# A change to a kernel

A Trainium2 kernel in Tile for eight cores. Each change is traced through the code before it is run; then its result is given, and at the end why.

## The inputs

From the reference program:

~~~python
kernel_name = 'mk_prb_d1_jaxref_r8_2f543c'
~~~

The reference program's inputs, by name, type and shape, before any split over the cores:

~~~text
L0_attn_hidden_states: bfloat16 [4, 512, 256]
L0_attn_Wq: bfloat16 [256, 4096]
L0_attn_Wk: bfloat16 [256, 512]
L0_attn_Wv: bfloat16 [256, 512]
L0_attn_Wo: bfloat16 [4096, 256]
L0_attn_q_norm_w: bfloat16 [128]
L0_attn_k_norm_w: bfloat16 [128]
L0_ffn_w_gating: bfloat16 [2, 256, 1024]
L0_ffn_w_linear: bfloat16 [1024, 256]
~~~

## The kernel

This version passes the check below.

~~~python
from contextlib import ExitStack
import ml_dtypes
import numpy as np
import concourse.tile as tile
from concourse import bass, mybir
BF = mybir.dt.bfloat16
F32 = mybir.dt.float32
U16 = mybir.dt.uint16
I32 = mybir.dt.int32
ALU = mybir.AluOpType
ACTF = mybir.ActivationFunctionType
ET = mybir.EngineType
P = 128
NT = 4
EPS_LN = 1e-5
EPS_RMS = 1e-6
GROUP = [list(range(8))]
LAG = 3
def input_shard_spec():
    b = ("core_a", "core_b")
    return {
        "L0_attn_hidden_states": (b, None, None),
        "L0_attn_Wq": (None, "hbm"),
        "L0_attn_Wk": (None, "hbm"),
        "L0_attn_Wv": (None, "hbm"),
        "L0_attn_Wo": ("hbm", None),
        "L0_ffn_w_gating": (None, None, "hbm"),
        "L0_ffn_w_linear": ("hbm", None),
    }
def _rope():
    inv = (1.0 / 1000000.0 ** (np.arange(0, 128, 2, dtype=np.float32) / 128)).astype(np.float32)
    f = np.outer(np.arange(512, dtype=np.float32), inv).astype(np.float32)
    e = np.concatenate([f, f], -1).T
    s = np.sin(e)
    s[:64] *= -1
    return np.ascontiguousarray(np.stack([np.cos(e), s], 1).astype(ml_dtypes.bfloat16))
def kernel(tc: tile.TileContext, ins: dict, outs: list) -> None:
    nc = tc.nc
    out = outs[0]
    hid = ins["L0_attn_hidden_states"]
    V, S, G, T, SP = nc.vector, nc.scalar, nc.gpsimd, nc.tensor, nc.sync
    with ExitStack() as ctx:
        cst = ctx.enter_context(tc.tile_pool(name="cst", bufs=1))
        wk = ctx.enter_context(tc.tile_pool(name="wk", bufs=2))
        psQ = ctx.enter_context(tc.tile_pool(name="psQ", bufs=2, space=bass.MemoryType.PSUM))
        psB = ctx.enter_context(tc.tile_pool(name="psB", bufs=1, space=bass.MemoryType.PSUM))
        psS = ctx.enter_context(tc.tile_pool(name="psS", bufs=2, space=bass.MemoryType.PSUM))
        psO = ctx.enter_context(tc.tile_pool(name="psO", bufs=1, space=bass.MemoryType.PSUM))
        psT = ctx.enter_context(tc.tile_pool(name="psT", bufs=1, space=bass.MemoryType.PSUM))
        def c(shape, dt, name):
            return cst.tile(shape, dt, name=name)
        x_sb = c([P, NT, 256], BF, "x_sb")
        wk_sb = c([P, 2, 256], BF, "wk_sb")
        wv_sb = c([P, 2, 256], BF, "wv_sb")
        rp = c([P, 2, 512], BF, "rp")
        wrow = c([1, 2, 256], BF, "wrow")
        one = c([1, 1], BF, "one")
        wq_sb = c([P, 2, 2048], BF, "wq_sb")
        wg_sb = c([P, 4, 512], BF, "wg_sb")
        wl_sb = c([P, 4, 256], BF, "wl_sb")
        wo_sb = c([P, 16, 256], BF, "wo_sb")
        ident = c([P, P], BF, "ident")
        swp = c([P, P], BF, "swp")
        inv128 = c([P, 1], BF, "inv128")
        wf = c([P, 4], F32, "wf")
        epsc = c([P, 2], F32, "epsc")
        tabs = [c([P, 2, 512], BF, "tab0"), c([P, 2, 512], BF, "tab1")]
        xn32 = c([P, NT, 256], F32, "xn32")
        xnb = c([P, NT, 256], BF, "xnb")
        xm = c([P, NT, 256], BF, "xm")
        xq = c([P, NT, 256], BF, "xq")
        xT = c([P, 2, 512], BF, "xT")
        xqT = c([P, 2, 512], BF, "xqT")
        kf = c([P, 2, 512], BF, "kf")
        rk = c([P, 2, 4], F32, "rk")
        v1 = c([P, NT, 2, 130], BF, "v1")
        wgq = c([P, 4, 512], BF, "wgq")
        wgm = c([P, 4, 512], BF, "wgm")
        wlq = c([P, 1024], BF, "wlq")
        wlm = c([P, 1024], BF, "wlm")
        gl = c([P, 4, 512], BF, "gl")
        ab = c([P, 4, 512], BF, "ab")
        am = c([P, 4, 512], BF, "am")
        act = c([P, 4, 512], BF, "act")
        oT = c([P, 16, 512], BF, "oT")
        recs = c([P, 16, 4], F32, "recs")
        mines = {qt: c([P, 256], BF, f"mine{qt}") for qt in range(NT)}
        recvs = {qt: c([P, 8, 256], BF, f"recv{qt}") for qt in range(NT)}
        rope = nc.inline_tensor(_rope(), name="rope_table")
        def v3(a):
            return a.rearrange("p (j n) -> p j n", j=4)
        units = [dict(kind="k", g=g) for g in range(2)]
        for qt in range(NT - 1, -1, -1):
            for u4 in range(4):
                units.append(dict(kind="q", qt=qt, u4=u4, g=u4 // 2))
        NU = len(units)
        def get(i):
            return units[i] if 0 <= i < NU else None
        def pe_proj(u):
            ps = u["ps"] = psQ.tile([P, 512], F32, name="qps", tag="qps")
            if u["kind"] == "k":
                for k in range(2):
                    T.matmul(ps[:], wk_sb[:, k, u["g"] * P : (u["g"] + 1) * P], xT[:, k, :], start=(k == 0), stop=(k == 1))
            else:
                qt = u["qt"]
                for j in range(4):
                    h = u["u4"] * 4 + j
                    for k in range(2):
                        T.matmul(ps[:, j * P : (j + 1) * P], wq_sb[:, k, h * P : (h + 1) * P], xT[:, k, qt * P : (qt + 1) * P], start=(k == 0), stop=(k == 1))
        def act_evac(u):
            u["qb"] = wk.tile([P, 512], BF, name="qb", bufs=5)
            u["sq"] = wk.tile([P, 512], BF, name="sq", bufs=3)
            u["qs"] = wk.tile([P, 512], BF, name="qs", bufs=5)
            S.copy(out=u["qb"][:], in_=u["ps"][:])
            if u["kind"] == "q":
                S.activation(out=u["sq"][:], in_=u["ps"][:], func=ACTF.Square)
            else:
                G.tensor_tensor(out=u["sq"][:], in0=u["qb"][:], in1=u["qb"][:], op=ALU.mult)
            if u.get("pe_swap"):
                return
            SP.dma_start(out=u["qs"][0:64, :], in_=u["qb"][64:128, :])
            SP.dma_start(out=u["qs"][64:128, :], in_=u["qb"][0:64, :])
        def tab_of(u, i):
            if u["kind"] == "k":
                return v3(tabs[1][:, i, :])
            return tabs[0][:, i, u["qt"] * P : (u["qt"] + 1) * P].unsqueeze(1).to_broadcast([P, 4, P])
        def pe_swap(u):
            u["qs"] = psS.tile([P, 512], F32, name="qsp", tag="s")
            T.matmul(u["qs"][:], swp[:], u["qb"][:], start=True, stop=True)
        def pe_ssq(u):
            pool, tag = (psB, "ss") if u["kind"] == "q" else (psT, "tp")
            u["ss"] = pool.tile([P, 512], F32, name="ss" + u["kind"], tag=tag)
            for j in range(4):
                T.matmul(u["ss"][:, j : j + 1], u["sq"][:, j * P : (j + 1) * P], inv128[:], start=True, stop=True)
        def act_rsqrt(u):
            ln = wk.tile([P, 4], F32, name="ln")
            S.activation(out=ln[:], in_=u["ss"][:, 0:4], func=ACTF.Ln, bias=epsc[:, 0:1])
            if u["kind"] == "k":
                dst = rk[:, u["g"], :]
            else:
                u["rq"] = wk.tile([P, 4], BF, name="rq")
                dst = u["rq"][:]
            S.activation(out=dst, in_=ln[:], func=ACTF.Exp, scale=-0.5)
        def pe_bcast(u):
            for j in range(4):
                T.matmul(u["ss"][:, j * P : (j + 1) * P], u["rq"][:, j : j + 1].to_broadcast([P, P]), ident[:], start=True, stop=True)
        def dve_t(u):
            u["t"] = wk.tile([P, 512], BF, name="rt", bufs=4)
            V.tensor_tensor(out=v3(u["t"][:]), in0=v3(u["qb"][:]), in1=tab_of(u, 0), op=ALU.mult)
        def pool_u(u, eng=None):
            u["u"] = wk.tile([P, 512], BF, name="ru", bufs=3)
            (eng or G).tensor_tensor(out=v3(u["u"][:]), in0=v3(u["qs"][:]), in1=tab_of(u, 1), op=ALU.mult)
        def dve_fin(u):
            if u["kind"] == "k":
                V.tensor_tensor(out=kf[:, u["g"], :], in0=u["t"][:], in1=u["u"][:], op=ALU.add)
                return
            V.tensor_tensor(out=u["t"][:], in0=u["t"][:], in1=u["u"][:], op=ALU.add)
            u["qf"] = wk.tile([P, 512], BF, name="qf", bufs=3)
            V.tensor_tensor(out=u["qf"][:], in0=u["t"][:], in1=u["ss"][:], op=ALU.mult)
        def pe_s(u, kt):
            s = psS.tile([P, 512], F32, name="s", tag="s")
            u.setdefault("s", {})[kt] = s
            T.matmul(s[:], kf[:, u["g"], kt * P : (kt + 1) * P], u["qf"][:], start=True, stop=True)
        def act_exp(u, kt):
            pt = wk.tile([P, 512], BF, name=f"pt{kt}", tag=f"pt{kt}", bufs=3)
            u.setdefault("pt", {})[kt] = pt
            S.activation(out=pt[:], in_=u["s"][kt][:], func=ACTF.Exp, scale=rk[:, u["g"], kt : kt + 1])
        def pool_mask(u):
            pt = u["pt"][u["qt"]]
            G.affine_select(out=pt[:], in_=pt[:], compare_op=ALU.is_ge, fill=0.0, base=0, pattern=[[0, 4], [1, P]], channel_multiplier=-1)
        def pe_pv(u, b):
            if b == 0:
                u["o"] = psO.tile([P, 2, 512], F32, name="o", tag="o")
            qt = u["qt"]
            kts = kt_order(qt)[1:] + [qt]
            for j in (2 * b, 2 * b + 1):
                for i, kt in enumerate(kts):
                    T.matmul(u["o"][:, b, (j % 2) * 129 : (j % 2) * 129 + 129], u["pt"][kt][:, j * P : (j + 1) * P], v1[:, kt, u["g"], 0:129], start=(i == 0), stop=(i == qt))
        def kt_order(qt):
            return [qt] + list(range(qt))
        def dve_norm(u):
            ov = u["o"][:, :, 0:258].rearrange("p b (j e) -> p b j e", j=2)
            rec = recs[:, u["qt"] * 4 + u["u4"], :].rearrange("p (b j o) -> p b j o", b=2, o=1)
            V.reciprocal(out=rec, in_=ov[:, :, :, 128:129])
            u["on"] = wk.tile([P, 512], BF, name="on", bufs=3)
            V.tensor_tensor(out=u["on"][:].rearrange("p (b j d) -> p b j d", b=2, j=2), in0=ov[:, :, :, 0:128], in1=rec.to_broadcast([P, 2, 2, 128]), op=ALU.mult)
        def pe_tr(u):
            u["tp"] = psT.tile([P, 4, P], BF, name="tpo", tag="tp")
            for j in range(4):
                T.transpose(u["tp"][:, j, :], u["on"][:, j * P : (j + 1) * P], ident[:])
        def dve_ot(u):
            V.tensor_copy(out=oT[:, u["u4"] * 4 : u["u4"] * 4 + 4, u["qt"] * P : (u["qt"] + 1) * P], in_=u["tp"][:])
        def y_out(qt):
            y = psT.tile([P, 256], F32, name="y", tag="tp")
            for m in range(4):
                T.matmul(y[:], act[:, m, qt * P : (qt + 1) * P], wlq[:, m * 256 : (m + 1) * 256], start=(m == 0), stop=False)
            for h in range(16):
                T.matmul(y[:], oT[:, h, qt * P : (qt + 1) * P], wo_sb[:, h, :], start=False, stop=(h == 15))
            V.scalar_tensor_tensor(out=mines[qt][:], in0=x_sb[:, qt, :], scalar=0.5, in1=y[:], op0=ALU.mult, op1=ALU.add)
        def e4m3_m(m, src):
            V.tensor_scalar(m.bitcast(U16), src.bitcast(U16), 0x7F80, None, ALU.bitwise_and)
            V.tensor_scalar(m, m, 2.0**-6, 24.0, ALU.max, ALU.mult)
        def e4m3_r(dst, src, m):
            V.tensor_tensor(out=dst, in0=src, in1=m, op=ALU.add)
            V.tensor_tensor(out=dst, in0=dst, in1=m, op=ALU.subtract)
        def quant(dst, src, m):
            e4m3_m(m, src)
            e4m3_r(dst, src, m)
        def quant_x(t):
            e4m3_m(xm[:, t, :], xnb[:, t, :])
            e4m3_r(xq[:, t, :], xn32[:, t, :], xm[:, t, :])
        def xq_tr(t):
            tp = psT.tile([P, 2, P], BF, name="tpx", tag="tp")
            for k in range(2):
                T.transpose(tp[:, k, :], xq[:, t, k * P : (k + 1) * P], ident[:])
            V.tensor_copy(out=xqT[:, :, t * P : (t + 1) * P], in_=tp[:])
        def ffn():
            S.preload_act_table_set("gelu_apprx_tanh_and_others")
            for mp in range(2):
                up = psO.tile([P, 2, 512], F32, name="up", tag="o")
                gps = []
                for mm in range(2):
                    m = mp * 2 + mm
                    gp = psS.tile([P, 512], F32, name="gp", tag="s")
                    for k in range(2):
                        T.matmul(gp[:], wgq[:, k, m * P : (m + 1) * P], xqT[:, k, :], start=(k == 0), stop=(k == 1))
                    S.activation(out=gl[:, m, :], in_=gp[:], func=ACTF.Gelu_apprx_tanh)
                for mm in range(2):
                    m = mp * 2 + mm
                    for k in range(2):
                        T.matmul(up[:, mm, :], wgq[:, 2 + k, m * P : (m + 1) * P], xqT[:, k, :], start=(k == 0), stop=(k == 1))
                    V.tensor_tensor(out=ab[:, m, :], in0=gl[:, m, :], in1=up[:, mm, :], op=ALU.mult)
            S.preload_act_table_set("natural_log_exp_and_others")
        with tc.manual_schedule(engines={ET.PE, ET.Activation, ET.DVE, ET.Pool, ET.SP}):
            xv = hid[0].rearrange("(t p) f -> p t f", p=P)
            wqv = ins["L0_attn_Wq"][:, :].rearrange("(c p) n -> p c n", p=P)
            SP.dma_start(out=x_sb[:, 0:2, :], in_=xv[:, 0:2, :])
            S.dma_start(out=x_sb[:, 2:4, :], in_=xv[:, 2:4, :])
            SP.dma_start(out=wk_sb[:], in_=ins["L0_attn_Wk"][:, :].rearrange("(c p) n -> p c n", p=P))
            for i, nm in enumerate(("L0_attn_q_norm_w", "L0_attn_k_norm_w")):
                w = ins[nm][:].rearrange("(o r d) -> o r d", o=1, r=1).to_broadcast([1, 2, P])
                S.dma_start(out=wrow[:, i, :].rearrange("o (r d) -> o r d", r=2), in_=w)
            S.preload_act_table_set("natural_log_exp_and_others")
            SP.dma_start(out=rp[:], in_=rope[:, :, :])
            for u4 in range(4):
                SP.dma_start(out=wq_sb[:, :, u4 * 512 : (u4 + 1) * 512], in_=wqv[:, :, u4 * 512 : (u4 + 1) * 512])
                if u4 == 0:
                    SP.dma_start(out=wv_sb[:], in_=ins["L0_attn_Wv"][:, :].rearrange("(c p) n -> p c n", p=P))
                if u4 == 1:
                    SP.dma_start(out=wg_sb[:], in_=ins["L0_ffn_w_gating"][:, :, :].rearrange("g (c p) n -> p (g c) n", p=P))
            V.memset(epsc[:, 0:1], EPS_RMS)
            V.memset(epsc[:, 1:2], EPS_LN)
            V.memset(one[:], 1.0)
            G.memset(ident[:], 0.0)
            G.affine_select(out=ident[:], in_=ident[:], compare_op=ALU.not_equal, fill=1.0, base=0, pattern=[[-1, P]], channel_multiplier=1)
            G.memset(inv128[:], 1.0 / 128.0)
            G.memset(v1[:, :, :, 128:130], 1.0)
            G.dma_start(out=wl_sb[:], in_=ins["L0_ffn_w_linear"][:, :].rearrange("(c p) n -> p c n", p=P))
            G.dma_start(out=wo_sb[:], in_=ins["L0_attn_Wo"][:, :].rearrange("(h p) n -> p h n", p=P))
            V.tensor_copy(out=swp[:, 0:64], in_=ident[:, 64:128])
            V.tensor_copy(out=swp[:, 64:128], in_=ident[:, 0:64])
            mv = c([P, NT, 2], F32, "mv")
            rs = c([P, NT], F32, "rs")
            rl = c([P, NT], F32, "rl")
            nmr = c([P, NT], F32, "nmr")
            sts = [wk.tile([P, 6], F32, name="st", bufs=4) for t in range(NT)]
            for t in range(NT):
                V.bn_stats(out=sts[t][:], in_=x_sb[:, t, :])
            for t in range(NT):
                V.bn_aggr(out=mv[:, t, :], in_=sts[t][:])
            S.activation(out=rl[:], in_=mv[:, :, 1], func=ACTF.Ln, bias=epsc[:, 1:2])
            S.activation(out=rs[:], in_=rl[:], func=ACTF.Exp, scale=-0.5)
            wps = psT.tile([P, 512], F32, name="wps", tag="tp")
            for i in range(2):
                for j in range(2):
                    T.matmul(wps[:, 2 * i + j : 2 * i + j + 1], wrow[:, i, 64 * j : 64 * j + P], one[:], start=True, stop=True)
            V.tensor_copy(out=wf[:, 0:2], in_=wps[:, 0:2])
            V.tensor_scalar(wf[:, 2:4], wps[:, 2:4], 128.0**-0.5, None, ALU.mult)
            V.scalar_tensor_tensor(out=nmr[:], in0=mv[:, :, 0], scalar=-1.0, in1=rs[:], op0=ALU.mult, op1=ALU.mult)
            for t in range(NT):
                V.tensor_scalar(xnb[:, t, :], x_sb[:, t, :], rs[:, t : t + 1], nmr[:, t : t + 1], ALU.mult, ALU.add)
            for j in range(2):
                S.activation(out=tabs[1][:, j, :], in_=rp[:, j, :], func=ACTF.Copy, scale=wf[:, 2 + j : 3 + j])
                G.tensor_scalar(tabs[0][:, j, :], rp[:, j, :], wf[:, j : j + 1], None, ALU.mult)
            for t, (pool, tag) in enumerate(((psT, "tp"), (psS, "s"), (psS, "s"), (psB, "ss"))):
                tp = pool.tile([P, 2, P], BF, name="tpx", tag=tag)
                for k in range(2):
                    T.transpose(tp[:, k, :], xnb[:, t, k * P : (k + 1) * P], ident[:])
                if t % 2 == 0:
                    V.tensor_copy(out=xT[:, :, t * P : (t + 1) * P], in_=tp[:])
                else:
                    S.copy(out=xT[:, :, t * P : (t + 1) * P], in_=tp[:])
            K0, K1, Q0, Q1, Q2 = units[:5]
            K0["pe_swap"] = Q0["pe_swap"] = True
            pe_proj(K0)
            pe_proj(Q0)
            act_evac(K0)
            act_evac(Q0)
            pe_swap(K0)
            dve_t(K0)
            pool_u(K0, V)
            dve_fin(K0)
            pe_proj(Q1)
            pe_swap(Q0)
            pe_ssq(Q0)
            act_rsqrt(Q0)
            dve_t(Q0)
            pool_u(Q0, V)
            pe_bcast(Q0)
            dve_fin(Q0)
            pe_ssq(K0)
            act_rsqrt(K0)
            act_evac(Q1)
            dve_t(Q1)
            vp = psO.tile([P, 2, 512], F32, name="vp", tag="o")
            for kt in range(4):
                for k in range(2):
                    T.matmul(vp[:, kt // 2, (kt % 2) * 256 : (kt % 2) * 256 + 256], xT[:, k, kt * P : (kt + 1) * P], wv_sb[:, k, :], start=(k == 0), stop=(k == 1))
            pe_proj(K1)
            pe_ssq(Q1)
            pe_proj(Q2)
            act_evac(K1)
            act_evac(Q2)
            for half in range(2):
                V.tensor_copy(out=v1[:, half * 2 : half * 2 + 2, :, 0:128], in_=vp[:, half, :].rearrange("p (t g d) -> p t g d", t=2, g=2))
            dve_t(K1)
            dve_t(Q2)
            def k1_rest():
                pool_u(K1, V)
                dve_fin(K1)
            def xn_f32(t):
                G.tensor_scalar(xn32[:, t, :], x_sb[:, t, :], rs[:, t : t + 1], nmr[:, t : t + 1], ALU.mult, ALU.add)
            bg = {}
            bg[0] = [k1_rest]
            bg[1] = [lambda: quant(wgq[:, 0, :], wg_sb[:, 0, :], wgm[:, 0, :])]
            bg[2] = [lambda: quant(wgq[:, 1, :], wg_sb[:, 1, :], wgm[:, 1, :])]
            bg[3] = [lambda: quant(wgq[:, 2, :], wg_sb[:, 2, :], wgm[:, 2, :])]
            bg[4] = [lambda: quant(wgq[:, 3, :], wg_sb[:, 3, :], wgm[:, 3, :])]
            bg[5] = [lambda t=t: quant_x(t) for t in range(2)]
            bg[6] = [lambda t=t: quant_x(t) for t in range(2, 4)]
            bg[8] = [lambda m=m: quant(act[:, m, :], ab[:, m, :], am[:, m, :]) for m in range(2)]
            bg[9] = [lambda m=m: quant(act[:, m, :], ab[:, m, :], am[:, m, :]) for m in range(2, 4)]
            bg[10] = [lambda: quant(wlq[:], wl_sb[:].rearrange("p a n -> p (a n)"), wlm[:])]
            xq_at = 6
            ffn_at = 7
            y_at = {10: 3, 11: 2, 13: 1, 17: 0}
            NQ = NU - 2
            for n in range(NQ + 3):
                u = get(n + 2) if n < NQ else None
                uA = get(n + 2 + LAG) if n + 2 + LAG < NU else None
                uR = get(n + 4) if n + 4 < NU else None
                uB = get(n + 3) if n + 3 < NU else None
                uD = get(n + 1) if n + 1 >= 2 and n + 1 < NU else None
                uE = get(n) if n >= 2 and n < NU else None
                if uB:
                    act_rsqrt(uB)
                    pool_u(uB)
                kts = kt_order(u["qt"]) if u else []
                for kt in kts[:2]:
                    pe_s(u, kt)
                    act_exp(u, kt)
                    if kt == u["qt"]:
                        pool_mask(u)
                if n < 4:
                    xn_f32(n)
                if uA:
                    pe_proj(uA)
                    act_evac(uA)
                if uE:
                    pe_tr(uE)
                    dve_ot(uE)
                if n == 0:
                    pe_ssq(K1)
                    act_rsqrt(K1)
                if uB:
                    pe_bcast(uB)
                    dve_fin(uB)
                if uA:
                    dve_t(uA)
                for kt in kts[2:3]:
                    pe_s(u, kt)
                    act_exp(u, kt)
                for f in bg.get(n, []):
                    f()
                if uD:
                    pe_pv(uD, 0)
                for kt in kts[3:]:
                    pe_s(u, kt)
                    act_exp(u, kt)
                if uD:
                    pe_pv(uD, 1)
                    dve_norm(uD)
                if uR:
                    pe_ssq(uR)
                if n == xq_at:
                    for t in range(NT):
                        xq_tr(t)
                if n == ffn_at:
                    ffn()
                if n in y_at:
                    y_out(y_at[n])
        order = [3, 2, 1, 0]
        with tc.collective(replica_groups=GROUP, shared_outs=[recvs[q][:] for q in order], sems=4) as cc:
            for i, qt in enumerate(order):
                cc.remote_dma_broadcast_einops(recvs[qt][:], mines[qt][:], remote_sem=cc.sems[i], repeat="R p f -> S p R f")
            for i, qt in enumerate(order):
                cc.wait_inc(cc.sems[i], 16, acquire=[recvs[qt][:]])
        for qt in order:
            rv = recvs[qt][:].rearrange("p (b two) f -> p b two f", two=2)
            fin = wk.tile([P, 4, 256], BF, name="fin")
            V.tensor_tensor(out=fin[:], in0=rv[:, :, 0, :], in1=rv[:, :, 1, :], op=ALU.add)
            SP.dma_start(out=out[:, qt * P : (qt + 1) * P, :].rearrange("b p f -> p b f"), in_=fin[:])
~~~

## The check

Each version is built for the chip and then run in the instruction-level simulator with its race detector on. The run must end, and the outputs must be finite and agree with the reference within bounds. A version can fail by a data race, a semaphore race, a deadlock, NaN or inf, wrong values, a read of memory that it has not written, or a refusal by the build. The simulator fills memory that was never written with NaN and refuses most reads of bytes that still belong to an earlier tile. Tile gives a tile its slot at its first write; tiles of one tag take their slots in the order in which the code first writes them, while other ready work may be reordered; a deadlock over slots is found when the kernel is built.

## Change 1, to the kernel above

~~~diff
--- before.py
+++ after.py
@@ -209,27 +209,28 @@
         def quant_x(t):
             e4m3_m(xm[:, t, :], xnb[:, t, :])
             e4m3_r(xq[:, t, :], xn32[:, t, :], xm[:, t, :])
-        def xq_tr(t):
-            tp = psT.tile([P, 2, P], BF, name="tpx", tag="tp")
-            for k in range(2):
-                T.transpose(tp[:, k, :], xq[:, t, k * P : (k + 1) * P], ident[:])
-            V.tensor_copy(out=xqT[:, :, t * P : (t + 1) * P], in_=tp[:])
+        def xq_tr():
+            tp = psT.tile([P, NT, 2, P], BF, name="tpq", tag="tp")
+            for t in range(NT):
+                for k in range(2):
+                    T.transpose(tp[:, t, k, :], xq[:, t, k * P : (k + 1) * P], ident[:])
+            V.tensor_copy(out=xqT[:].rearrange("p k (t q) -> p t k q", t=NT), in_=tp[:])
         def ffn():
             S.preload_act_table_set("gelu_apprx_tanh_and_others")
+            go = psO.tile([P, 2, 512], F32, name="go", tag="o")
             for mp in range(2):
-                up = psO.tile([P, 2, 512], F32, name="up", tag="o")
-                gps = []
                 for mm in range(2):
                     m = mp * 2 + mm
-                    gp = psS.tile([P, 512], F32, name="gp", tag="s")
+                    gp = psS.tile([P, 512], F32, name="gp", tag="s")[:] if mp == 0 else go[:, mm, :]
                     for k in range(2):
-                        T.matmul(gp[:], wgq[:, k, m * P : (m + 1) * P], xqT[:, k, :], start=(k == 0), stop=(k == 1))
-                    S.activation(out=gl[:, m, :], in_=gp[:], func=ACTF.Gelu_apprx_tanh)
+                        T.matmul(gp, wgq[:, k, m * P : (m + 1) * P], xqT[:, k, :], start=(k == 0), stop=(k == 1))
+                    S.activation(out=gl[:, m, :], in_=gp, func=ACTF.Gelu_apprx_tanh)
                 for mm in range(2):
                     m = mp * 2 + mm
+                    up = psQ.tile([P, 512], F32, name="up", tag="qps")
                     for k in range(2):
-                        T.matmul(up[:, mm, :], wgq[:, 2 + k, m * P : (m + 1) * P], xqT[:, k, :], start=(k == 0), stop=(k == 1))
-                    V.tensor_tensor(out=ab[:, m, :], in0=gl[:, m, :], in1=up[:, mm, :], op=ALU.mult)
+                        T.matmul(up[:], wgq[:, 2 + k, m * P : (m + 1) * P], xqT[:, k, :], start=(k == 0), stop=(k == 1))
+                    V.tensor_tensor(out=ab[:, m, :], in0=gl[:, m, :], in1=up[:], op=ALU.mult)
             S.preload_act_table_set("natural_log_exp_and_others")
         with tc.manual_schedule(engines={ET.PE, ET.Activation, ET.DVE, ET.Pool, ET.SP}):
             xv = hid[0].rearrange("(t p) f -> p t f", p=P)
@@ -332,18 +333,16 @@
                 G.tensor_scalar(xn32[:, t, :], x_sb[:, t, :], rs[:, t : t + 1], nmr[:, t : t + 1], ALU.mult, ALU.add)
             bg = {}
             bg[0] = [k1_rest]
-            bg[1] = [lambda: quant(wgq[:, 0, :], wg_sb[:, 0, :], wgm[:, 0, :])]
-            bg[2] = [lambda: quant(wgq[:, 1, :], wg_sb[:, 1, :], wgm[:, 1, :])]
-            bg[3] = [lambda: quant(wgq[:, 2, :], wg_sb[:, 2, :], wgm[:, 2, :])]
-            bg[4] = [lambda: quant(wgq[:, 3, :], wg_sb[:, 3, :], wgm[:, 3, :])]
-            bg[5] = [lambda t=t: quant_x(t) for t in range(2)]
-            bg[6] = [lambda t=t: quant_x(t) for t in range(2, 4)]
-            bg[8] = [lambda m=m: quant(act[:, m, :], ab[:, m, :], am[:, m, :]) for m in range(2)]
-            bg[9] = [lambda m=m: quant(act[:, m, :], ab[:, m, :], am[:, m, :]) for m in range(2, 4)]
-            bg[10] = [lambda: quant(wlq[:], wl_sb[:].rearrange("p a n -> p (a n)"), wlm[:])]
-            xq_at = 6
+            for i in range(4):
+                bg.setdefault(1 + i, []).insert(0, lambda t=i: quant_x(t))
+                bg[2 + i] = bg.get(2 + i, []) + [lambda i=i: quant(wgq[:, i, :], wg_sb[:, i, :], wgm[:, i, :])]
+                bg[8 + i] = [lambda m=i: quant(act[:, m, :], ab[:, m, :], am[:, m, :])]
+            for i in range(2):
+                f2 = wl_sb[:].rearrange("p a n -> p (a n)")
+                bg.setdefault(8 + i, []).append(lambda i=i: quant(wlq[:, i * 512 : i * 512 + 512], f2[:, i * 512 : i * 512 + 512], wlm[:, i * 512 : i * 512 + 512]))
+            xq_at = 5
             ffn_at = 7
-            y_at = {10: 3, 11: 2, 13: 1, 17: 0}
+            y_at = {12: 3, 13: 2, 14: 1, 17: 0}
             NQ = NU - 2
             for n in range(NQ + 3):
                 u = get(n + 2) if n < NQ else None
@@ -366,9 +365,6 @@
                 if uA:
                     pe_proj(uA)
                     act_evac(uA)
-                if uE:
-                    pe_tr(uE)
-                    dve_ot(uE)
                 if n == 0:
                     pe_ssq(K1)
                     act_rsqrt(K1)
@@ -380,21 +376,27 @@
                 for kt in kts[2:3]:
                     pe_s(u, kt)
                     act_exp(u, kt)
-                for f in bg.get(n, []):
-                    f()
                 if uD:
                     pe_pv(uD, 0)
+                if uE:
+                    pe_tr(uE)
+                    dve_ot(uE)
                 for kt in kts[3:]:
                     pe_s(u, kt)
                     act_exp(u, kt)
+                if n < 1:
+                    for f in bg.get(n, []):
+                        f()
                 if uD:
                     pe_pv(uD, 1)
                     dve_norm(uD)
+                if n >= 1:
+                    for f in bg.get(n, []):
+                        f()
                 if uR:
                     pe_ssq(uR)
                 if n == xq_at:
-                    for t in range(NT):
-                        xq_tr(t)
+                    xq_tr()
                 if n == ffn_at:
                     ffn()
                 if n in y_at:
~~~

### Trace

**Step 1. The diff, hunk by hunk.**
- `xq_tr` fills one psT tile `tpq` `[P, NT, 2, P]` BF (tag "tp") with eight transposes, and one copy drains it into `xqT`.
- `ffn` takes gate products from psS (mp 0) or `go` (psO, tag "o", mp 1). Up products come from psQ, tag "qps".
- The `bg` table is rebuilt; `xq_at` goes 6 to 5; `y_at` moves y 3, 2, 1 to 12, 13, 14.
- `pe_tr`/`dve_ot` move from after `act_evac` to after `pe_pv(uD, 0)`.
- `bg` runs later: before `pe_pv(uD, 1)` for n = 0, after `dve_norm` for n >= 1. `xq_tr()` is called once.

**Step 2. Size and shape of the new transpose tile.** Does `tpq` fit a bank? 4·2·128 elements of 2 bytes are 2048 bytes, exactly one bank, and psT has one. Each `tp[:, t, k, :]` starts at a multiple of 256 bytes and holds 128 elements. The Trainium skill's PSUM page warns that a bf16 transpose writes word pairs and never accumulates; here each run is even, unit step and 4-byte aligned, so each element lands at its own address. Bits cleared by later transposes cost nothing, since nothing in this bank accumulates during the tile's life.

The copy writes `xqT[:].rearrange("p k (t q) -> p t k q", t=NT)`, shape [128, 4, 2, 128], from a tile of the same shape. For t=1, k=1 the destination is `xqT[:, 1, 128:256]`, which is what the old per-t copy wrote. There are three free dims, and VectorE may read bf16 from PSUM. Values and legality hold.

**Step 3. The `bg` table by hand.** The loop mixes `insert` and reassignment, so could an entry be lost?
- i=0: bg[1]=[x0], bg[2]=[w0], bg[8]=[a0].
- i=1: bg[2]=[x1, w0], bg[3]=[w1], bg[9]=[a1].
- i=2: bg[3]=[x2, w1], bg[4]=[w2], bg[10]=[a2].
- i=3: bg[4]=[x3, w2], bg[5]=[w3], bg[11]=[a3].

The second loop appends to bg[8] and bg[9] the halves 0:512 and 512:1024 of `wlq`. The closures bind `t=i`, `i=i`, `m=i`; `f2` is the same view in both trips. All four x blocks, four w chunks, four act chunks and both wl halves are present.

**Step 4. Producers before consumers.** `quant_x(t)` runs at n = 1+t and reads `xn32[:, t, :]`, written by `xn_f32(n)` at n = t. For t=3 that is write at 3, read at 4. `xq_tr()` at n=5 follows x3 at 4. `ffn()` at n=7 reads `wgq`, complete at n=5, and `xqT`, complete at n=5. `ab` is written at 7, and its chunks are quantized at 8, 9, 10 and 11. The first `y_out` is at 12, after a3 at 11 and wl half 1 at 9. Nothing is read unwritten.

**Step 5. `y_out` against `oT`.** Units 2–5 are qt 3, 6–9 qt 2, 10–13 qt 1, 14–17 qt 0. `dve_ot(uE)` runs for unit n at trip n. y 3 at 12 needs unit 5; y 2 at 13 needs unit 9; y 1 at 14 needs unit 13; y 0 at 17 needs unit 17. In trip 17 `pe_tr`/`dve_ot` stand above `y_out`. The range reaches n = 18, so all four fire, before the collective reads `mines`.

**Step 6. The moved `pe_tr`.** Is `u["on"]` ready? Unit n was `uD` in trip n−1, where `dve_norm` wrote `on`. First trip n=2: unit 2, normed at n=1. Last, n=17: unit 17, normed at n=16. At most one `on` is waiting, with bufs=3.

The "tp" slot in the main loop: each user is drained right beside its fill, by `dve_ot`, by the `xqT` copy, by the `y` result, or by `act_rsqrt(K1)` at n=0. In trip 5 the order is `tpo`, `dve_ot`, `tpq`, copy. No tile of this tag has a reader that follows the next tile's first write.

**Step 7. Moved `k1_rest`.** It runs at n=0 after `kts[3:]`. Do those score matmuls need its `kf`? Unit 2 has `g`=0 and reads `kf[:, 0, ...]`, finished by `dve_fin(K0)`. Group 1 first appears with unit 4 at n=2. At n=0 `uD` is None, so no PV is affected. No rt or ru tile is first written between the old place and the new one, so those slot orders stand.

**Step 8. `ffn` slots and cycles.** `go` is created first but first written in mp 1. In trip 7 the preceding "o" tile is unit 8's, drained by `dve_norm(uD)` before `ffn`. The next "o" tile starts in trip 8 and waits for the gelu reads of `go`, which precede it.

For psQ, the last earlier tile is unit 12's `ps`, read only by the copy and Square in `act_evac`, both issued earlier in trip 7. The four `up` tiles share two slots: `up` 2 waits for the DVE multiply of `up` 0, which waits for gelu 0, which waits for gate 0. PE issues gate 0, gate 1, up 0, up 1, go 0, go 1, up 2, up 3. Each wait points backward on every queue, so no cycle appears. In trip 8 `pe_proj` takes a slot freed by the multiply of `up` 2.

**Step 9. Banks and flags in `ffn`.** `go[:, 0, :]` and `go[:, 1, :]` are 2048 bytes apart, so `start` in one does not clear the other's bits. Each `up` fills one bank and finishes before another group opens there. The gelu read of one half and PE's write of the other touch different banks. The multiply has one PSUM input (`up[:]`); `gl` is SBUF. The psS `gp` is already an AP through `[:]`, and `gp` is passed without a second slice. All four gelus still stand between the two table preloads.

**Step 10. Space and arithmetic.** No SBUF tile is added, and PSUM stays at 2+1+2+2+1 = 8 banks. Splitting `wlq` into halves is elementwise, so rounding is the same. Each masked `xm`, `wgm`, `am`, `wlm` slice is private to its chunk.

**Step 11. Weighing.** No fault is found. The riskiest access is `go` borrowing the attention output's slot in the middle of the pipeline; it is closed by `dve_norm(uD)` standing before `ffn()` in trip 7, while the next `pe_pv(uD, 0)` comes only in trip 8. Next is the psQ reuse, closed by the copy and Square in `act_evac`. The forecast is that the version passes.

Verdict before the run: it passes the check (chance of passing: 92 in 100).

### Result

The version passed the check.

## Why change 1 passed

A near version read memory that it had not written, or went out of bounds:

~~~text
concourse.bass_interp.WorkerFailure: Worker process crashed during simulation: 1 (exit code 1), 2 (exit code 1), 3 (exit code 1), 4 (exit code 1), 5 (exit code 1), 6 (exit code 1), 7 (exit code 1), 8 (exit code 1)
Worker 1 raised RuntimeError: Attempt to read data for sbuf tensor wgq_141 (id: 32) accessed memory that's uninitialized
(The other workers' errors are in this exception's `raised`, and on stderr.)
~~~

From that version to this one:

~~~diff
--- before.py
+++ after.py
@@ -335,5 +335,5 @@
             bg[0] = [k1_rest]
             for i in range(4):
-                bg[1 + i] = [lambda t=i: quant_x(t)]
+                bg.setdefault(1 + i, []).insert(0, lambda t=i: quant_x(t))
                 bg[2 + i] = bg.get(2 + i, []) + [lambda i=i: quant(wgq[:, i, :], wg_sb[:, i, :], wgm[:, i, :])]
                 bg[8 + i] = [lambda m=i: quant(act[:, m, :], ab[:, m, :], am[:, m, :])]
~~~

The easiest place to break was the rebuilt `bg` table, where two statements of one loop use the same keys: trip i writes a weight chunk to `bg[2 + i]`, and trip i+1 places `quant_x` at `bg[1 + (i + 1)]`, the same key. The line `bg.setdefault(1 + i, []).insert(0, lambda t=i: quant_x(t))` keeps the earlier entry, giving bg[2]=[x1, w0], bg[3]=[x2, w1], bg[4]=[x3, w2], bg[5]=[w3].

The near version assigned `bg[1 + i] = [lambda t=i: quant_x(t)]`. Trips 1, 2 and 3 then replaced bg[2], bg[3] and bg[4], dropping w0, w1 and w2, so only `wgq[:, 3, :]` was ever written. `ffn` in trip 7 reads `wgq[:, k, ...]` for k = 0 and 1 in its first gate product. The message names `wgq` as uninitialized; it does not name the instruction, likely that matmul. The rule comes from Python's list assignment in the code, and from the message.

The other risks close too. `go` takes the "o" slot only after `dve_norm(uD)` in trip 7, and `tpq` fills exactly one 2048-byte bank.

The trace in hindsight. Step 3 decided it: it asked whether an entry could be lost, and its recount, from bg[1]=[x0] to bg[5]=[w3], agrees with the code. Step 4 follows from it: `wgq` is complete at n=5, before `ffn` at n=7. Recounts of step 8 (unit 8 as `uD`, unit 12 as `uA`, unit 13 taking the slot of `up` 2) and step 10 (2+1+2+2+1 = 8 banks) also hold. The pass agrees with the slot reasoning of steps 6 and 8 in the simulator; a run on a chip is not run. No step rested on left-out lines.

To carry over. When a schedule table of closures is rebuilt by a loop whose statements write overlapping keys, expand it trip by trip and check that each buffer chunk's producer survives and runs before its first read.
